# A change to a kernel

A Trainium2 kernel in raw Bass. Each change is traced through the code before it is run; then its result is given, and at the end why.

## The inputs

From the reference program:

~~~python
kernel_name = 'mk_gnn_preln_d4_gnn_r8_49b0ad'
~~~

The reference program's inputs, by name, type and shape:

~~~text
x: float32 [6250, 128]
src: int32 [206250]
dst: int32 [206250]
edge_attr_3: float32 [206250, 3]
edge_weight: float32 [206250]
L0_gnn_W: float32 [128, 128]
L0_gnn_attn_l: float32 [4, 32]
L0_gnn_attn_r: float32 [4, 32]
L0_gnn_bias: float32 [128]
L0_gnn_Wo: float32 [128, 128]
L0_gnn_bo: float32 [128]
L0_gnn_gamma: float32 [128]
L0_gnn_beta: float32 [128]
L1_gnn_weight: float32 [128, 128]
L1_gnn_lin1_w: float32 [128, 128]
L1_gnn_lin1_b: float32 [128]
L1_gnn_lin2_w: float32 [128, 128]
L1_gnn_lin2_b: float32 [128]
L2_gnn_W_up0: float32 [32, 32]
L2_gnn_W_up1: float32 [32, 32]
L2_gnn_mlp_w0: float32 [8, 64]
L2_gnn_mlp_b0: float32 [64]
L2_gnn_mlp_w1: float32 [64, 64]
L2_gnn_mlp_b1: float32 [64]
L2_gnn_mlp_w2: float32 [64, 128]
L2_gnn_mlp_b2: float32 [128]
L2_gnn_W_out0: float32 [64, 32]
L2_gnn_W_out1: float32 [64, 32]
L3_gnn_W: float32 [128, 128]
L3_gnn_bias: float32 [128]
L3_gnn_ln_gamma: float32 [128]
L3_gnn_ln_beta: float32 [128]
~~~

## The kernel

This version passes the check below. Parts that the changes do not touch are left out, as marked.

~~~python
import concourse.bass as bass
from concourse import mybir
from contextlib import ExitStack
import numpy as np
F32, BF16, I32 = mybir.dt.float32, mybir.dt.bfloat16, mybir.dt.int32
ALU = mybir.AluOpType
ACT = mybir.ActivationFunctionType
AX = mybir.AxisListType.X
P = 128
N = 6250
E = 206250
C = 128
H, F = 4, 32
NB = 8
HID = 64
TN = (N + P - 1) // P
NPAD = (TN + 1) * P
TG = 7
U = 4
B0 = 32
PIECE = 8
T = 51 * B0
GROUPS = T // U
# ... lines 24 to 30 stand in the diff
EPS = 1e-5
CI, CJ, CT, CP, CR, CN, C1, CO, CZ, CEND = 0, 128, 256, 384, 385, 386, 387, 388, 516, 645
MARKS = 6 * P
TP = 102
HEADW = B0 + 1
ROWM = 4 * H * HEADW + 4 * B0
# ... lines 37 to 50 left out
        self.eng, self.sem, self.done, self.step, self.per = eng, sem, 0, None, 0
# ... lines 52 to 84 left out
        step(n, n // slots, n % slots)
def uses(total, slots, r):
    return (total - r + slots - 1) // slots
def build(nc, a, out):
    ctx = ExitStack()
    def dram(name, shape, dt=F32):
        return nc.dram_tensor(name, shape, dt, kind="Internal").ap()
    table0 = dram("table0", [NPAD, W0])
    limbs0 = dram("limbs0", [NPAD, 3 * H], BF16)
    table1 = dram("table1", [NPAD, W1])
    table2 = dram("table2", [NPAD, C])
    table3 = dram("table3", [NPAD, C])
    sums1 = [dram(f"sums1_{i}", [NPAD, W1]) for i in range(COPIES)]
    src_f = dram("src_f", [T, P])
    rel_f = dram("rel_f", [T, P])
    edge_marks = dram("edge_marks", [T, MARKS])
    tile_marks = dram("tile_marks", [BATCHES, ROWM])
    basis = dram("basis", [GROUPS * 2 * NB, 2 * P])
    used_sems = []
    with ctx:
        def clear_semaphores():
            with nc.Block() as block:
                @block.gpsimd
                def _(pool):
                    for each in used_sems:
                        pool.sem_clear(each)
            used_sems.clear()
        def alloc(stack):
            def sb(name, shape, dt=F32):
                return stack.enter_context(nc.sbuf_tensor(name, shape, dt))
            def ps(name, shape, dt=F32):
                return stack.enter_context(nc.psum_tensor(name, shape, dt))
            def one_sem(name):
                used_sems.append(stack.enter_context(nc.semaphore(name)))
                return used_sems[-1]
            def sem(name, n=None):
                return one_sem(name) if n is None else [one_sem(f"{name}{i}") for i in range(n)]
            return sb, ps, sem
        sb, _, _ = alloc(ctx)
# ... lines 124 to 129 stand in the diff
        X = sb("X", [P, TN, C])
        HN = sb("HN", [P, NPAD])
        ACC = sb("ACC", [P, 2, NPAD])
        SRC = sb("SRC", [P, T])
        REL = sb("REL", [P, T])
        DINV = sb("DINV", [P, TN])
        RSTD = sb("RSTD", [P, TN])
        D0 = sb("D0", [1, T], I32)
        ident = K[:, CI:CJ]
# ... lines 139 to 146 left out
        def windows(eng, tile):
            _, firsts = nc.values_load_multi_w_load_instructions(
                D0[0:1, bass.ds(tile, U)], engines=(eng.engine,), min_val=0, max_val=N,
                skip_runtime_bounds_check_because="a dst is a node number, and padding edges end at N")
# ... lines 151 to 261 stand in the diff
            with ExitStack() as st:
                sb, ps, sem = alloc(st)
                hnR = None if hn is not None else sb(f"hnR{L}", [P, 2, TG, C])
                turnedR = None if turned is not None else sb(f"turnedR{L}", [P, 2, TG * C])
                junk = sb(f"junk{L}", [P, TG, C])
                mean = sb(f"mean{L}", [P, TN])
                tiny = sb(f"tiny{L}", [P, 1])
                psT = ps(f"psT{L}", [P, 1 if project else 2, 8, C])
                psM = ps(f"psM{L}", [P, 8, C])
                s_chain, s_tiny, s_hn, s_sq, s_std, s_t, s_turned, s_prod, s_done, s_ones, s_out = (sem(f"{n}_j{L}") for n in (
                    "s_chain", "s_tiny", "s_hn", "s_sq", "s_std", "s_t", "s_turned", "s_prod", "s_done", "s_ones", "s_out"))
                def tiles(g):
                    return slice(g * TG, (g + 1) * TG)
                def centred(g):
# ... lines 276 to 279 left out
                with nc.Block() as block:
                    @block.sync
                    def _(sp):
                        load(sp)
                        if width > C:
                            sp.wait_ge(s_ones, 1)
                        for g in range(steps):
                            sp.wait_ge(s_done, g + 1)
                            sp.dma_start(table[g * TG * P:(g + 1) * TG * P, :].rearrange("(t p) c -> p t c", p=P), TAB[:, tiles(g), :]).then_inc(s_out, 16)
                        sp.dma_start(table[TN * P:NPAD, :], TAB[:, 0, :]).then_inc(s_out, 16)
                        sp.wait_ge(s_out, 16 * (steps + 1))
                    if pool is not None:
                        @block.gpsimd
                        def _(gpsimd):
                            pool(gpsimd)
# ... lines 295 to 343 left out
                    def _(pe):
                        def turn(g):
                            pe.wait_ge(s_hn, g + 1)
                            behind = g - (0 if project else 1)
                            if behind > 0:
                                pe.wait_ge(s_turned, behind)
                            for i in range(TG):
                                done = nc.tensor.transpose(psT[:, 0 if project else g % 2, i, :], centred(g)[:, i, :], ident)
                            done.then_inc(s_t, 1)
# ... lines 353 to 368 left out
                                products(g)
                        else:
                            turn(0)
                            for g in range(steps):
# ... lines 373 to 490 stand in the diff
            R = 3
            last = BATCHES - 1
            tail_tiles = EDGE_GROUPS * U - last * B0
            pieces = B0 // PIECE
# ... lines 495 to 500 left out
            target = sb("target0", [P, H, B0])
            hotT = sb("hotT0", [P, 2, PIECE, P], BF16)
            hots = [HN[:, 0:B0 * P].rearrange("p (t e) -> p t e", t=B0), spare[:, 0:B0 * P].rearrange("p (t e) -> p t e", t=B0)]
            marks = spare[:, B0 * P:B0 * P + R * MARKS].rearrange("p (r m) -> p r m", r=R)
            relB = [HN[:, (B0 + q * PIECE) * P:(B0 + (q + 1) * PIECE) * P] for q in range(2)] + [sb(f"relB0{q}", [P, PIECE * P])[:, :] for q in range(2, pieces)]
            rowm = sb("rowm0", [1, R, ROWM])
# ... lines 507 to 520 left out
            share = sb("share0", [1, H])
            spread = sb("spread0", [1, H, F])
            psE = ps("psE0", [P, 512])
            psS = ps("psS0", [R0, 512])
# ... lines 525 to 533 stand in the diff
            s_index = sem("s_index_e0", RI)
            s_erw, s_marks, s_rowm = (sem(n, R) for n in ("s_erw_e0", "s_marks_e0", "s_rowm_e0"))
            s_rel = sem("s_rel_e0", pieces)
            wide = H * HEADW
            def flatten(ap):
                return ap.rearrange("o h t -> o (h t)")
            with nc.Block() as block:
                @block.sync
                def _(sp):
                    def indices(n):
                        if n >= RI:
                            sp.wait_ge(s_rows[n % R], 16 * B0 * ((n - RI) // R + 1))
                        sp.dma_start(index[:, n % RI, :], a["src_batches"][n:n + 1, :, :].rearrange("b p t -> (b p) t")).then_inc(s_index[n % RI], 16)
                    def limbs(n):
                        r = n % R
                        if n >= R:
                            sp.wait_ge(s_turned, pieces * (n - R + 1))
                        for k in range(B0):
                            if k % U == 0:
                                firsts = windows(sp, n * B0 + k)
# ... lines 554 to 565 stand in the diff
                        if n + 2 < BATCHES:
                            indices(n + 2)
                        limbs(n)
                        flags(n)
                        if n % 8 == 7 and n // 8 < COPIES:
                            sp.dma_start(sums1[n // 8].rearrange("(t p) c -> p t c", p=P), K[:, CZ:CEND].unsqueeze(1).to_broadcast([P, NPAD // P, W1])).then_inc(s_clear, 16)
                    for r in range(RI):
                        sp.wait_ge(s_index[r], 16 * uses(BATCHES, RI, r))
                    for r in range(R):
                        sp.wait_ge(s_marks[r], 16 * H * uses(BATCHES, R, r))
                        sp.wait_ge(s_rowm[r], 16 * uses(BATCHES, R, r))
                        sp.wait_ge(s_erw[r], 16 * B0 * uses(BATCHES, R, r))
                @block.gpsimd
                def _(pool):
# ... lines 580 to 593 left out
                def _(act):
                    def fetch(n, q):
                        act.dma_start(relB[q], rel_f[n * B0 + q * PIECE:n * B0 + (q + 1) * PIECE, :].rearrange("t e -> (t e)").unsqueeze(0).to_broadcast([P, PIECE * P])).then_inc(s_rel[q], 16)
                    def one_hotsT(n, q):
                        act.wait_ge(s_rel[q], 16 * n + 16)
                        if n * pieces + q > 1:
                            act.wait_ge(s_turned, n * pieces + (q - 1))
                        nc.scalar.activation(relB[q], relB[q], ACT.Abs, bias=K[:, CN:CN + 1]).then_inc(s_abs, 1)
                        act.wait_ge(s_abs, n * pieces + (q + 1))
                        nc.scalar.activation(hotT[:, q % 2, :, :].rearrange("p t e -> p (t e)"), relB[q], ACT.Relu, bias=K[:, C1:C1 + 1], scale=-1.0).then_inc(s_hotT, 1)
                    def two(n, first):
                        if n < BATCHES:
                            for q in (first, first + 1):
                                one_hotsT(n, q)
                            if n + 1 < BATCHES:
# ... lines 609 to 616 stand in the diff
                    two(0, 2)
                    two(1, 0)
                    for n in range(BATCHES):
                        act.wait_ge(s_peak, n + 1)
                        nc.scalar.activation(decay[:, :], decay[:, :], ACT.Exp).then_inc(s_decay, 1)
                        act.wait_ge(s_shift, n + 1)
                        nc.scalar.activation(weight[:, :], weight[:, :], ACT.Exp).then_inc(s_exp, 1)
                        two(n + 1, 2)
                        two(n + 2, 0)
                    for q in range(pieces):
                        act.wait_ge(s_rel[q], 16 * BATCHES)
# ... lines 628 to 641 stand in the diff
                        cuts, keep, inF, inL, onF, onL = (marks[:, r, i * P:(i + 1) * P] for i in range(6))
                        cuts1 = marks[:, r, 1:P + 1]
                        cutF, keepF, cutB, keepB = (rowm[:, r, i * wide:(i + 1) * wide] for i in range(4))
                        linkF, joinF, linkB, joinB = (rowm[:, r, 4 * wide + i * B0:4 * wide + (i + 1) * B0].unsqueeze(1).to_broadcast([1, H, B0])
                                                      for i in range(4))
                        part = B0 // 4
                        for q in range(4):
                            done = one_hots(hots[s][:, q * part:(q + 1) * part, :], 4 * n + q)
                            if q == 3:
                                done.then_inc(s_hot, 1)
# ... lines 652 to 725 left out
                    for n in range(BATCHES):
                        chunk(n, lambda j: add(n - 1, j))
                    for j in range(J):
# ... lines 729 to 735 stand in the diff
                        r = n % R
                        if q == 0:
                            pe.wait_ge(s_erw[r], 16 * B0 * (n // R) + 16 * B0)
                        pe.wait_ge(s_hotT, n * pieces + (q + 1))
                        for k in range(q * PIECE, (q + 1) * PIECE):
                            done = nc.tensor.matmul(psE[:, k * 3 * H:(k + 1) * 3 * H], hotT[:, q % 2, k % PIECE, :], er[:, r, k, :], start=True, stop=True)
                        done.then_inc(s_turned, 1)
# ... lines 743 to 1262 left out
                        def _(sp):
                            sp.dma_start(index[:, :], a["src_cols"]).then_inc(s_index, 16)
                            def load(n, g, r):
                                sp.wait_ge(s_mid, n + 1)
                                sp.dma_start(base[:, r, :], basis[bass.ds(n * 2 * NB, 2 * NB), :]).then_inc(s_base[r], 16)
                            ring(sp, EDGE_GROUPS, R, load)
                            for r in range(R):
                                sp.wait_ge(s_base[r], 16 * uses(EDGE_GROUPS, R, r))
# ... lines 1271 to 1284 left out
                        def _(act):
                            def silus(n, g, r):
                                act.wait_ge(s_h0, n + 1)
                                nc.scalar.activation(h1[:, :], psA[:, 0, :], ACT.Silu, bias=b01[:, 0:1]).then_inc(s_h1, 1)
                                act.wait_ge(s_h1p, n + 1)
                                nc.scalar.activation(h2[:, r % 2, :], psA[:, 1, :], ACT.Silu, bias=b01[:, 1:2]).then_inc(s_h2, 1)
                            straight(EDGE_GROUPS, R, silus)
# ... lines 1292 to 1435 left out
                    def _(sp):
                        sp.dma_start(index[:, :], a["src_cols"]).then_inc(s_index, 16)
                        for i, name in enumerate(("bias", "ln_gamma", "ln_beta")):
                            sp.dma_start(rowsB[:, i, :], a["L3_gnn_" + name].unsqueeze(0).to_broadcast([P, C])).then_inc(s_rowsB, 16)
                        sp.wait_ge(s_index, 16)
# ... lines 1441 to 1495 left out
                    def _(pe):
                        def sums(n, g, r):
                            pe.wait_ge(s_hot, n + 1)
                            pe.wait_ge(s_rows[r], 16 * U * g + 16 * U)
                            for u in range(U):
                                pe.wait_ge(s_free, n * U + (u + 1))
                                nc.tensor.matmul(psS[:, u, 0:P], rows[:, r, u, :], hot[:, r % 2, u, :], start=True, stop=True).then_inc(s_sum, 1)
                        straight(EDGE_GROUPS, R, sums)
# ... lines 1504 to 1514 left out
                def tiles(g):
                    return slice(g * TG, (g + 1) * TG)
                with nc.Block() as block:
                    @block.sync
                    def _(sp):
                        for g in range(steps):
                            sp.wait_ge(s_sum, g + 1)
                            end = min((g + 1) * TG, TN - 1)
                            sp.dma_start(out[g * TG * P:end * P, :].rearrange("(t p) c -> p t c", p=P), X[:, g * TG:end, :]).then_inc(s_out, 16)
                        sp.dma_start(out[(TN - 1) * P:N, :], X[0:N - (TN - 1) * P, TN - 1, :]).then_inc(s_out, 16)
                        sp.wait_ge(s_out, 16 * (steps + 1))
                    @block.tensor
                    def _(pe):
                        for g in range(steps):
                            if g > 1:
                                pe.wait_ge(s_agg, g - 1)
                            for i in range(TG):
                                at = (g * TG + i) * P
                                done = nc.tensor.transpose(psT[:, g % 2, i, :], ACC[:, 0, at:at + P], ident)
                            done.then_inc(s_turn, 1)
# ... lines 1535 to 1615 left out
~~~

## The check

Each version is built for the chip and then run in the instruction-level simulator with its race detector on. The run must end, and the outputs must be finite and agree with the reference within bounds. A version can fail by a data race, a semaphore race, a deadlock, NaN or inf, wrong values, a read of memory that it has not written, or a refusal by the build. The simulator fills memory that was never written with NaN and refuses most reads of bytes that still belong to an earlier tile.

## Change 1, to the kernel above

~~~diff
--- before.py
+++ after.py
@@ -24,7 +24,7 @@
 EDGE_GROUPS = -(-E // (P * U))
 LOOP = -(-E // (P * U * 2))
 BATCHES = -(-E // (P * B0))
-W0 = 2 * H + C
+W0 = H + C
 W1 = C + 1
 COPIES = U
 BIG = 1e30
@@ -124,6 +124,7 @@
         def pool_sems(name, n):
             return [ctx.enter_context(nc.semaphore(f"{name}{i}")) for i in range(n)]
         s_marked, s_clear = pool_sems("s_marked", 1)[0], pool_sems("s_clear", 1)[0]
+        s_ranked = pool_sems("s_ranked", 1)[0]
         gathered0, scattered1 = pool_sems("gathered0_", 3), pool_sems("scattered1_", U)
         gathered2, gathered3 = pool_sems("gathered2_", 4), pool_sems("gathered3_", 4)
         K = sb("K", [P, CEND])
@@ -151,111 +152,6 @@
             return firsts
         def flat(ap):
             return ap.rearrange("t e -> (t e)").rearrange("(p k) -> p k", p=P)
-        def node_stage(L, width, table, load, n_load, prepare, ones=0, extra=None, scale=None, clear=False, limbs=None):
-            with ExitStack() as st:
-                sb, ps, sem = alloc(st)
-                hn = HN[:, 0:TN * C].rearrange("p (t c) -> p t c", t=TN)
-                TAB = sb(f"TAB{L}", [P, TN, width + ones])
-                sq = TAB[:, :, 0:C]
-                WT = sb(f"WT{L}", [P, width])
-                WX = sb(f"WX{L}", [P, 2 * C])
-                mean = sb(f"mean{L}", [P, TN])
-                var = sb(f"var{L}", [P, TN])
-                turn = sb(f"turn{L}", [P, TG, C])
-                turned = sb(f"turned{L}", [P, TG, C])
-                psT = ps(f"psT{L}", [P, 8, C])
-                psM = ps(f"psM{L}", [P, 8, 2 * C])
-                s_w, s_chain, s_var, s_sqrt, s_rows, s_t, s_ht, s_prod, s_tab, s_done, s_ones, s_out = (sem(f"{n}_{L}") for n in (
-                    "s_w", "s_chain", "s_var", "s_sqrt", "s_rows", "s_t", "s_ht", "s_prod", "s_tab", "s_done", "s_ones", "s_out"))
-                s_clear, s_limbs = sem(f"s_clear_{L}"), sem(f"s_limbs_{L}")
-                if limbs is not None:
-                    LIMB = sb(f"LIMB{L}", [P, TN, 3, H], BF16)
-                    rest = sb(f"rest{L}", [P, TN, H])
-                steps = TN // TG
-                with nc.Block() as block:
-                    @block.sync
-                    def _(sp):
-                        if clear:
-                            sp.wait_ge(s_clear, 1)
-                        load(sp, WT, WX, s_w)
-                        sp.wait_ge(s_w, 16 * n_load)
-                        sp.wait_ge(s_done, steps)
-                        if ones:
-                            sp.wait_ge(s_ones, 1)
-                        sp.dma_start(table[0:TN * P, :].rearrange("(t p) c -> p t c", p=P), TAB[:, :, :]).then_inc(s_out, 16)
-                        sp.dma_start(table[TN * P:NPAD, :], TAB[:, 0, :]).then_inc(s_out, 16)
-                        if limbs is not None:
-                            sp.wait_ge(s_limbs, 1)
-                            sp.dma_start(limbs[0:TN * P, :].rearrange("(t p) c -> p t c", p=P), LIMB[:, :, :, :].rearrange("p t l h -> p t (l h)")).then_inc(s_out, 16)
-                            sp.dma_start(limbs[TN * P:NPAD, :], LIMB[:, 0, :, :].rearrange("p l h -> p (l h)")).then_inc(s_out, 16)
-                        sp.wait_ge(s_out, 32 if limbs is None else 64)
-                    @block.vector
-                    def _(dve):
-                        link = Chain(dve, s_chain)
-                        if clear:
-                            nc.vector.memset(WX[:, :], 0.0).then_inc(s_clear, 1)
-                        dve.wait_ge(s_w, 16 * n_load)
-                        prepare(link, WT, WX)
-                        link(nc.vector.reduce_sum(mean[:, :], X[:, :, :], axis=AX))
-                        link(nc.vector.tensor_scalar(mean[:, :], mean[:, :], 1.0 / C, None, ALU.mult))
-                        link(nc.vector.tensor_tensor(hn, X[:, :, :], mean[:, :].unsqueeze(2).to_broadcast([P, TN, C]), ALU.subtract))
-                        link(nc.vector.tensor_tensor(sq, hn, hn, ALU.mult))
-                        link(nc.vector.reduce_sum(var[:, :], sq, axis=AX))
-                        nc.vector.tensor_scalar(var[:, :], var[:, :], 1.0 / C, EPS, ALU.mult, ALU.add).then_inc(s_var, 1)
-                        dve.wait_ge(s_sqrt, 1)
-                        link(nc.vector.reciprocal(var[:, :], var[:, :]))
-                        link(nc.vector.tensor_tensor(hn, hn, var[:, :].unsqueeze(2).to_broadcast([P, TN, C]), ALU.mult))
-                        if ones:
-                            nc.vector.memset(TAB[:, :, width:width + ones], 1.0).then_inc(s_ones, 1)
-                        nc.vector.tensor_scalar(turn[:, :, :], hn[:, 0:TG, :], 0.0, None, ALU.max).then_inc(s_rows, 1)
-                        def store(at):
-                            if extra is not None:
-                                nc.vector.tensor_copy(extra[:, at, 0:C], psM[:, 0:TG, C:2 * C])
-                                nc.vector.tensor_copy(extra[:, at, C:2 * C], psT[:, 0:TG, :])
-                            if scale is None:
-                                nc.vector.tensor_copy(TAB[:, at, 0:width], psM[:, 0:TG, 0:width]).then_inc(s_done, 1)
-                            else:
-                                nc.vector.tensor_tensor(TAB[:, at, 0:width], psM[:, 0:TG, 0:width],
-                                                        scale[:, at].unsqueeze(2).to_broadcast([P, TG, width]), ALU.mult).then_inc(s_done, 1)
-                        with dve.Fori(0, steps - 1) as g:
-                            dve.wait_ge(s_t, g + 1)
-                            nc.vector.tensor_scalar(turn[:, :, :], hn[:, bass.ds((g + 1) * TG, TG), :], 0.0, None, ALU.max).then_inc(s_rows, 1)
-                            dve.wait_ge(s_prod, g + 1)
-                            store(bass.ds(g * TG, TG))
-                        dve.wait_ge(s_prod, steps)
-                        store(slice((steps - 1) * TG, TN))
-                        if limbs is not None:
-                            dve.wait_ge(s_done, steps)
-                            value = TAB[:, :, width - H:width]
-                            link(nc.vector.tensor_copy(LIMB[:, :, 0, :], value))
-                            link(nc.vector.tensor_tensor(rest[:, :, :], value, LIMB[:, :, 0, :], ALU.subtract))
-                            link(nc.vector.tensor_copy(LIMB[:, :, 1, :], rest[:, :, :]))
-                            link(nc.vector.tensor_tensor(rest[:, :, :], rest[:, :, :], LIMB[:, :, 1, :], ALU.subtract))
-                            nc.vector.tensor_copy(LIMB[:, :, 2, :], rest[:, :, :]).then_inc(s_limbs, 1)
-                    @block.scalar
-                    def _(act):
-                        act.wait_ge(s_var, 1)
-                        nc.scalar.activation(var[:, :], var[:, :], ACT.Sqrt).then_inc(s_sqrt, 1)
-                        with act.Fori(0, steps) as g:
-                            act.wait_ge(s_t, g + 1)
-                            nc.scalar.copy(turned[:, :, :], psT[:, 0:TG, :]).then_inc(s_ht, 1)
-                    @block.tensor
-                    def _(pe):
-                        with pe.Fori(0, steps) as g:
-                            pe.wait_ge(s_rows, g + 1)
-                            for i in range(TG):
-                                last = nc.tensor.transpose(psT[:, i, :], turn[:, i, :], ident)
-                            last.then_inc(s_t, 1)
-                            pe.wait_ge(s_ht, g + 1)
-                            for i in range(TG):
-                                if extra is None:
-                                    last = nc.tensor.matmul(psM[:, i, 0:width], turned[:, i, :], WT[:, :], start=True, stop=True)
-                                else:
-                                    nc.tensor.matmul(psM[:, i, 0:C], turned[:, i, :], WT[:, :], start=True, stop=True)
-                                    nc.tensor.matmul(psM[:, i, C:2 * C], turned[:, i, :], WX[:, 0:C], start=True, stop=True)
-                                    last = nc.tensor.matmul(psT[:, i, :], turned[:, i, :], WX[:, C:2 * C], start=True, stop=True)
-                            last.then_inc(s_prod, 1)
-                            pe.wait_ge(s_done, g + 1)
         def join(L, table, TAB, WT, load, prepare, update, project=None, first=None, pool=None, act_first=None, hn=None, turned=None, scale=None):
             steps, half = TN // TG, 4
             width = TAB.shape[2]
@@ -373,118 +269,210 @@
                                 if g + 1 < steps:
                                     turn(g + 1)
                                 products(g)
-        def load0(sp, WT, WX, s_w):
-            sp.dma_start(WT[:, 0:C], a["L0_gnn_W"]).then_inc(s_w, 16)
-            for i, name in enumerate(("L0_gnn_attn_l", "L0_gnn_attn_r")):
-                row = a[name].rearrange("h f -> (h f)").unsqueeze(0)
-                sp.dma_start(WX[:, i * C:(i + 1) * C], row.to_broadcast([P, C])).then_inc(s_w, 16)
-        def prepare0(link, WT, WX):
-            for i in range(2):
-                part = WX[:, i * C:(i + 1) * C]
-                link(nc.vector.tensor_tensor(part, WT[:, 0:C], part, ALU.mult))
-                link(nc.vector.reduce_sum(WT[:, C + i * H:C + (i + 1) * H], part.rearrange("p (h f) -> p h f", h=H), axis=AX))
-        staged = ExitStack()
-        with staged:
-            sb, ps, sem = alloc(staged)
+        with ExitStack() as st:
+            sb, ps, sem = alloc(st)
             TT = T // TP
+            steps = TN // TG
+            W = W0 + H
+            SLOTS = 3
             src_i = sb("src_i", [P, T], I32)
             src_v = sb("src_v", [P, T])
             rel = sb("rel", [TP, TT, P])
             rowm = sb("rowm", [BATCHES, ROWM])
+            dcol_i = sb("dcol_i", [P, T], I32)
+            scol_i = sb("scol_i", [P, T], I32)
+            first_i = sb("first_i", [P, T], I32)
+            edge_i = sb("edge_i", [TP, TT, P], I32)
+            ends_i = sb("ends_i", [BATCHES, 4, B0], I32)
+            ends = sb("ends", [BATCHES, 4, B0])
+            joins = sb("joins", [BATCHES, 4, B0])
+            first_v = HN[:, 0:T]
+            edge = HN[0:TP, T:T + TT * P].rearrange("p (t e) -> p t e", t=TT)
             marks = ACC[0:TP, :, :].rearrange("p b n -> p (b n)")[:, 0:TT * MARKS].rearrange("p (t k e) -> p t k e", t=TT, k=6)
-            with ExitStack() as st:
-                sb, ps, sem = alloc(st)
-                dcol_i = sb("dcol_i", [P, T], I32)
-                scol_i = sb("scol_i", [P, T], I32)
-                first_i = sb("first_i", [P, T], I32)
-                first_v = HN[:, 0:T]
-                edge_i = sb("edge_i", [TP, TT, P], I32)
-                edge = sb("edge", [TP, TT, P])
-                ends_i = sb("ends_i", [BATCHES, 4, B0], I32)
-                ends = sb("ends", [BATCHES, 4, B0])
-                joins = sb("joins", [BATCHES, 4, B0])
-                s_const, s_in, s_x, s_pad, s_float, s_chain, s_none, s_edge, s_ends, s_rel, s_rowm, s_marks = (sem(n + "_m") for n in (
-                    "s_const", "s_in", "s_x", "s_pad", "s_float", "s_chain", "s_none", "s_edge", "s_ends", "s_rel", "s_rowm", "s_marks"))
-                half = TN // 2
-                with nc.Block() as block:
-                    @block.sync
-                    def _(sp):
-                        sp.dma_start(edge_i[:, :, :], a["dst_rows"].rearrange("(p t) e -> p t e", p=TP)).then_inc(s_edge, 16)
-                        sp.dma_start(X[:, 0:half, :], a["x"][0:half * P, :].rearrange("(t p) c -> p t c", p=P)).then_inc(s_x, 16)
-                        first, last = a["dst_first"], a["dst_last"]
-                        full = (BATCHES - 1) * B0
-                        sp.dma_start(ends_i[:, 0, :], first.rearrange("o (c t) -> (o c) t", t=B0)).then_inc(s_ends, 16)
-                        sp.dma_start(ends_i[:, 1, :], last.rearrange("o (c t) -> (o c) t", t=B0)).then_inc(s_ends, 16)
-                        sp.wait_ge(s_none, 1)
-                        sp.dma_start(ends_i[1:BATCHES, 2, :], last[:, B0 - 1:B0 - 1 + full].rearrange("o (c t) -> (o c) t", t=B0)).then_inc(s_ends, 16)
-                        sp.dma_start(ends_i[0:1, 2, 1:B0], last[:, 0:B0 - 1]).then_inc(s_ends, 16)
-                        sp.dma_start(ends_i[0:BATCHES - 1, 3, :], first[:, 1:1 + full].rearrange("o (c t) -> (o c) t", t=B0)).then_inc(s_ends, 16)
-                        sp.dma_start(ends_i[BATCHES - 1:BATCHES, 3, 0:B0 - 1], first[:, full + 1:T]).then_inc(s_ends, 16)
-                        sp.dma_start(dcol_i[:, :], a["dst_cols"]).then_inc(s_in, 16)
-                        sp.dma_start(first_i[:, :], a["dst_first"].to_broadcast([P, T])).then_inc(s_in, 16)
-                        sp.dma_start(scol_i[:, :], a["src_cols"]).then_inc(s_in, 16)
-                        sp.dma_start(src_i[:, :], flat(a["src_rows"])).then_inc(s_in, 16)
-                        sp.dma_start(D0[:, :], a["dst_first"]).then_inc(s_in, 16)
-                        sp.wait_ge(s_rel, 1)
-                        sp.dma_start(rel_f.rearrange("(p t) e -> p t e", p=TP), rel[:, :, :]).then_inc(s_marked, 16)
-                        sp.wait_ge(s_rowm, 1)
-                        sp.dma_start(tile_marks, rowm[:, :]).then_inc(s_marked, 16)
-                        sp.wait_ge(s_marks, 1)
-                        sp.dma_start(edge_marks.rearrange("(p t) m -> p t m", p=TP), marks.rearrange("p t k e -> p t (k e)")).then_inc(s_marked, 16)
-                        sp.wait_ge(s_float, 1)
-                        sp.dma_start(flat(src_f), src_v[:, :]).then_inc(s_marked, 16)
-                        sp.wait_ge(s_x, 48)
-                        sp.wait_ge(s_const, 16)
-                    @block.scalar
-                    def _(act):
-                        act.dma_start(X[:, half:TN - 1, :], a["x"][half * P:(TN - 1) * P, :].rearrange("(t p) c -> p t c", p=P)).then_inc(s_x, 16)
-                        act.dma_start(K[:, :], a["consts"]).then_inc(s_const, 16)
-                        act.wait_ge(s_pad, 1)
-                        act.dma_start(X[0:N - (TN - 1) * P, TN - 1, :], a["x"][(TN - 1) * P:N, :]).then_inc(s_x, 16)
-                    @block.vector
-                    def _(dve):
-                        link = Chain(dve, s_chain)
-                        def lowered(out_, in_):
-                            return nc.vector.tensor_scalar(out_, in_, -1.0, BIG, ALU.add, ALU.mult)
-                        nc.vector.memset(ends_i[:, 2:4, :], -1).then_inc(s_none, 1)
-                        nc.vector.memset(X[:, TN - 1, :], 0.0).then_inc(s_pad, 1)
-                        link(nc.vector.memset(rowm[:, :], 0.0))
-                        dve.wait_ge(s_edge, 16)
-                        link(nc.vector.tensor_copy(edge[:, :, :], edge_i[:, :, :]))
-                        first = edge[:, :, 0:1].to_broadcast([TP, TT, P])
-                        final = edge[:, :, P - 1:P].to_broadcast([TP, TT, P])
-                        nc.vector.tensor_tensor(rel[:, :, :], edge[:, :, :], first, ALU.subtract).then_inc(s_rel, 1)
-                        nc.vector.memset(marks[:, :, 1, 0:1], 0.0)
-                        nc.vector.tensor_tensor(marks[:, :, 1, 1:P], edge[:, :, 1:P], edge[:, :, 0:P - 1], ALU.is_equal)
-                        nc.vector.tensor_tensor(marks[:, :, 4, :], edge[:, :, :], first, ALU.is_equal)
-                        link(nc.vector.tensor_tensor(marks[:, :, 5, :], edge[:, :, :], final, ALU.is_equal))
-                        lowered(marks[:, :, 0, :], marks[:, :, 1, :])
-                        lowered(marks[:, :, 2:4, :], marks[:, :, 4:6, :]).then_inc(s_marks, 1)
-                        dve.wait_ge(s_ends, 16 * 6)
-                        link(nc.vector.tensor_copy(ends[:, :, :], ends_i[:, :, :]))
-                        pairs = ((1, 2), (0, 2), (0, 3), (1, 3))
-                        for i, (one, two) in enumerate(pairs):
-                            done = nc.vector.tensor_tensor(joins[:, i, :], ends[:, one, :], ends[:, two, :], ALU.is_equal)
-                        link(done)
-                        wide = H * HEADW
-                        for i, at in ((0, 1), (2, 0)):
-                            keep = rowm[:, (i + 1) * wide:(i + 2) * wide].rearrange("c (h t) -> c h t", h=H)
-                            done = nc.vector.tensor_copy(keep[:, :, at:at + B0], joins[:, i, :].unsqueeze(1).to_broadcast([BATCHES, H, B0]))
-                        link(done)
-                        for i in (0, 2):
-                            lowered(rowm[:, i * wide:(i + 1) * wide], rowm[:, (i + 1) * wide:(i + 2) * wide])
-                        for i, j in ((0, 1), (2, 3)):
-                            at = 4 * wide + i * B0
-                            lowered(rowm[:, at:at + B0], joins[:, j, :])
-                            done = nc.vector.tensor_copy(rowm[:, at + B0:at + 2 * B0], joins[:, j, :])
-                        done.then_inc(s_rowm, 1)
-                        dve.wait_ge(s_in, 16 * 5)
-                        nc.vector.tensor_copy(src_v[:, :], src_i[:, :]).then_inc(s_float, 1)
-                        nc.vector.tensor_copy(SRC[:, :], scol_i[:, :])
-                        nc.vector.tensor_copy(REL[:, :], dcol_i[:, :])
-                        link(nc.vector.tensor_copy(first_v, first_i[:, :]))
-                        link(nc.vector.tensor_tensor(REL[:, :], REL[:, :], first_v, ALU.subtract))
-            node_stage(0, W0, table0, load0, 3, prepare0, limbs=limbs0)
+            space = ACC[:, :, :].rearrange("p b n -> p (b n)")
+            centred = space[:, 0:2 * TG * C].rearrange("p (r t c) -> p r t c", r=2, t=TG)
+            turned = space[:, 2 * TG * C:4 * TG * C].rearrange("p (r t c) -> p r t c", r=2, t=TG)
+            junk = space[:, 4 * TG * C:5 * TG * C].rearrange("p (t c) -> p t c", t=TG)
+            TAB = space[:, 5 * TG * C:5 * TG * C + SLOTS * TG * W0].rearrange("p (r t c) -> p r t c", r=SLOTS, t=TG)
+            WT = sb("WT0", [P, W])
+            WX = sb("WX0", [P, 2 * C])
+            mean = sb("mean0", [P, TN])
+            tiny = sb("tiny0", [P, 1])
+            target = sb("target_s", [P, TN, H])
+            rest = sb("rest0", [P, TN, H])
+            LIMB = sb("LIMB0", [P, TN, 3, H], BF16)
+            psT = ps("psT0", [P, 2, 8, C])
+            psM = ps("psM0", [P, 8, 2 * C])
+            (s_const, s_w, s_pad, s_tiny, s_none, s_hn, s_sq, s_std, s_t, s_turned, s_prod, s_done, s_tab, s_limbs, s_out) = (sem(n + "_s") for n in (
+                "s_const", "s_w", "s_pad", "s_tiny", "s_none", "s_hn", "s_sq", "s_std", "s_t", "s_turned", "s_prod", "s_done", "s_tab", "s_limbs", "s_out"))
+            s_in, s_float, s_chain, s_edge, s_ends, s_rel, s_rowm, s_marks, s_small = (sem(n + "_m") for n in (
+                "s_in", "s_float", "s_chain", "s_edge", "s_ends", "s_rel", "s_rowm", "s_marks", "s_small"))
+            s_x = sem("s_x_s", steps)
+            def tiles(g):
+                return slice(g * TG, (g + 1) * TG)
+            with nc.Block() as block:
+                @block.sync
+                def _(sp):
+                    for g in range(steps):
+                        end = min((g + 1) * TG, TN - 1)
+                        sp.dma_start(X[:, g * TG:end, :], a["x"][g * TG * P:end * P, :].rearrange("(t p) c -> p t c", p=P)).then_inc(s_x[g], 16)
+                    sp.wait_ge(s_pad, 1)
+                    sp.dma_start(X[0:N - (TN - 1) * P, TN - 1, :], a["x"][(TN - 1) * P:N, :]).then_inc(s_x[steps - 1], 16)
+                    sp.dma_start(dcol_i[:, :], a["dst_cols"]).then_inc(s_in, 16)
+                    sp.dma_start(first_i[:, :], a["dst_first"].to_broadcast([P, T])).then_inc(s_in, 16)
+                    sp.dma_start(scol_i[:, :], a["src_cols"]).then_inc(s_in, 16)
+                    sp.dma_start(D0[:, :], a["dst_first"]).then_inc(s_in, 16)
+                    for g in range(steps):
+                        sp.wait_ge(s_done, g + 1)
+                        sp.dma_start(table0[g * TG * P:(g + 1) * TG * P, :].rearrange("(t p) c -> p t c", p=P), TAB[:, g % SLOTS, :, :]).then_inc(s_tab, 16)
+                    sp.wait_ge(s_limbs, 1)
+                    sp.dma_start(limbs0[0:TN * P, :].rearrange("(t p) c -> p t c", p=P), LIMB[:, :, :, :].rearrange("p t l h -> p t (l h)")).then_inc(s_out, 16)
+                    sp.dma_start(limbs0[TN * P:NPAD, :], LIMB[:, 0, :, :].rearrange("p l h -> p (l h)")).then_inc(s_out, 16)
+                    sp.wait_ge(s_float, 1)
+                    sp.dma_start(flat(src_f), src_v[:, :]).then_inc(s_small, 16)
+                    sp.wait_ge(s_rel, 1)
+                    sp.dma_start(rel_f.rearrange("(p t) e -> p t e", p=TP), rel[:, :, :]).then_inc(s_ranked, 16)
+                    sp.wait_ge(s_rowm, 1)
+                    sp.dma_start(tile_marks, rowm[:, :]).then_inc(s_small, 16)
+                    sp.wait_ge(s_marks, 1)
+                    sp.dma_start(edge_marks.rearrange("(p t) m -> p t m", p=TP), marks.rearrange("p t k e -> p t (k e)")).then_inc(s_marked, 16)
+                    sp.wait_ge(s_tab, 16 * steps)
+                    sp.wait_ge(s_out, 32)
+                    sp.wait_ge(s_small, 32)
+                    sp.wait_ge(s_ranked, 16)
+                @block.scalar
+                def _(act):
+                    act.dma_start(WT[:, 0:C], a["L0_gnn_W"]).then_inc(s_w, 16)
+                    for i, name in enumerate(("L0_gnn_attn_l", "L0_gnn_attn_r")):
+                        row = a[name].rearrange("h f -> (h f)").unsqueeze(0)
+                        act.dma_start(WX[:, i * C:(i + 1) * C], row.to_broadcast([P, C])).then_inc(s_w, 16)
+                    act.dma_start(K[:, :], a["consts"]).then_inc(s_const, 16)
+                    act.dma_start(edge_i[:, :, :], a["dst_rows"].rearrange("(p t) e -> p t e", p=TP)).then_inc(s_edge, 16)
+                    act.dma_start(src_i[:, :], flat(a["src_rows"])).then_inc(s_in, 16)
+                    first, final = a["dst_first"], a["dst_last"]
+                    full = (BATCHES - 1) * B0
+                    act.dma_start(ends_i[:, 0, :], first.rearrange("o (c t) -> (o c) t", t=B0)).then_inc(s_ends, 16)
+                    act.dma_start(ends_i[:, 1, :], final.rearrange("o (c t) -> (o c) t", t=B0)).then_inc(s_ends, 16)
+                    act.wait_ge(s_none, 1)
+                    act.dma_start(ends_i[1:BATCHES, 2, :], final[:, B0 - 1:B0 - 1 + full].rearrange("o (c t) -> (o c) t", t=B0)).then_inc(s_ends, 16)
+                    act.dma_start(ends_i[0:1, 2, 1:B0], final[:, 0:B0 - 1]).then_inc(s_ends, 16)
+                    act.dma_start(ends_i[0:BATCHES - 1, 3, :], first[:, 1:1 + full].rearrange("o (c t) -> (o c) t", t=B0)).then_inc(s_ends, 16)
+                    act.dma_start(ends_i[BATCHES - 1:BATCHES, 3, 0:B0 - 1], first[:, full + 1:T]).then_inc(s_ends, 16)
+                    act.wait_ge(s_tiny, 1)
+                    for g in range(steps):
+                        act.wait_ge(s_hn, g + 1)
+                        if g:
+                            act.wait_ge(s_std, g)
+                        for i in range(TG):
+                            at = g * TG + i
+                            done = nc.scalar.activation(junk[:, i, :], centred[:, g % 2, i, :], ACT.Square, accum_out=RSTD[:, at:at + 1])
+                        done.then_inc(s_sq, 1)
+                        act.wait_ge(s_t, g + 1)
+                        if g > 1:
+                            act.wait_ge(s_prod, g - 1)
+                        nc.scalar.activation(turned[:, g % 2, :, :], psT[:, g % 2, 0:TG, :], ACT.Relu).then_inc(s_turned, 1)
+                        act.wait_ge(s_sq, g + 1)
+                        nc.scalar.activation(RSTD[:, tiles(g)], RSTD[:, tiles(g)], ACT.Sqrt, bias=tiny[:, 0:1], scale=1.0 / C).then_inc(s_std, 1)
+                @block.vector
+                def _(dve):
+                    link = Chain(dve, s_chain)
+                    def lowered(out_, in_):
+                        return nc.vector.tensor_scalar(out_, in_, -1.0, BIG, ALU.add, ALU.mult)
+                    nc.vector.memset(X[:, TN - 1, :], 0.0).then_inc(s_pad, 1)
+                    nc.vector.memset(ends_i[:, 2:4, :], -1).then_inc(s_none, 1)
+                    nc.vector.memset(tiny[:, :], EPS).then_inc(s_tiny, 1)
+                    link(nc.vector.memset(rowm[:, :], 0.0))
+                    def centre(g):
+                        dve.wait_ge(s_x[g], 32 if g == steps - 1 else 16)
+                        link(nc.vector.reduce_sum(mean[:, tiles(g)], X[:, tiles(g), :], axis=AX))
+                        link(nc.vector.tensor_scalar(mean[:, tiles(g)], mean[:, tiles(g)], 1.0 / C, None, ALU.mult))
+                        if g > 1:
+                            dve.wait_ge(s_t, g - 1)
+                            dve.wait_ge(s_sq, g - 1)
+                        nc.vector.tensor_tensor(centred[:, g % 2, :, :], X[:, tiles(g), :], mean[:, tiles(g)].unsqueeze(2).to_broadcast([P, TG, C]), ALU.subtract).then_inc(s_hn, 1)
+                    def store(g):
+                        dve.wait_ge(s_std, g + 1)
+                        link(nc.vector.reciprocal(RSTD[:, tiles(g)], RSTD[:, tiles(g)]))
+                        dve.wait_ge(s_prod, g + 1)
+                        if g >= SLOTS:
+                            dve.wait_ge(s_tab, 16 * (g - SLOTS + 1))
+                        by = RSTD[:, tiles(g)].unsqueeze(2)
+                        nc.vector.tensor_tensor(target[:, tiles(g), :], psM[:, 0:TG, W0:W], by.to_broadcast([P, TG, H]), ALU.mult)
+                        nc.vector.tensor_tensor(TAB[:, g % SLOTS, :, :], psM[:, 0:TG, 0:W0], by.to_broadcast([P, TG, W0]), ALU.mult).then_inc(s_done, 1)
+                    centre(0)
+                    dve.wait_ge(s_w, 48)
+                    for i in range(2):
+                        part = WX[:, i * C:(i + 1) * C]
+                        link(nc.vector.tensor_tensor(part, WT[:, 0:C], part, ALU.mult))
+                        done = nc.vector.reduce_sum(WT[:, C + i * H:C + (i + 1) * H], part.rearrange("p (h f) -> p h f", h=H), axis=AX)
+                    done.then_inc(s_w, 1)
+                    for g in range(1, steps):
+                        centre(g)
+                        store(g - 1)
+                    store(steps - 1)
+                    dve.wait_ge(s_done, steps)
+                    link(nc.vector.tensor_copy(LIMB[:, :, 0, :], target[:, :, :]))
+                    link(nc.vector.tensor_tensor(rest[:, :, :], target[:, :, :], LIMB[:, :, 0, :], ALU.subtract))
+                    link(nc.vector.tensor_copy(LIMB[:, :, 1, :], rest[:, :, :]))
+                    link(nc.vector.tensor_tensor(rest[:, :, :], rest[:, :, :], LIMB[:, :, 1, :], ALU.subtract))
+                    nc.vector.tensor_copy(LIMB[:, :, 2, :], rest[:, :, :]).then_inc(s_limbs, 1)
+                    dve.wait_ge(s_in, 16 * 5)
+                    nc.vector.tensor_copy(src_v[:, :], src_i[:, :]).then_inc(s_float, 1)
+                    dve.wait_ge(s_edge, 16)
+                    link(nc.vector.tensor_copy(edge, edge_i[:, :, :]))
+                    first = edge[:, :, 0:1].to_broadcast([TP, TT, P])
+                    final = edge[:, :, P - 1:P].to_broadcast([TP, TT, P])
+                    nc.vector.tensor_tensor(rel[:, :, :], edge, first, ALU.subtract).then_inc(s_rel, 1)
+                    dve.wait_ge(s_ends, 16 * 6)
+                    link(nc.vector.tensor_copy(ends[:, :, :], ends_i[:, :, :]))
+                    pairs = ((1, 2), (0, 2), (0, 3), (1, 3))
+                    for i, (one, two) in enumerate(pairs):
+                        done = nc.vector.tensor_tensor(joins[:, i, :], ends[:, one, :], ends[:, two, :], ALU.is_equal)
+                    link(done)
+                    wide = H * HEADW
+                    for i, at in ((0, 1), (2, 0)):
+                        keep = rowm[:, (i + 1) * wide:(i + 2) * wide].rearrange("c (h t) -> c h t", h=H)
+                        done = nc.vector.tensor_copy(keep[:, :, at:at + B0], joins[:, i, :].unsqueeze(1).to_broadcast([BATCHES, H, B0]))
+                    link(done)
+                    for i in (0, 2):
+                        lowered(rowm[:, i * wide:(i + 1) * wide], rowm[:, (i + 1) * wide:(i + 2) * wide])
+                    for i, j in ((0, 1), (2, 3)):
+                        at = 4 * wide + i * B0
+                        lowered(rowm[:, at:at + B0], joins[:, j, :])
+                        done = nc.vector.tensor_copy(rowm[:, at + B0:at + 2 * B0], joins[:, j, :])
+                    done.then_inc(s_rowm, 1)
+                    nc.vector.tensor_copy(SRC[:, :], scol_i[:, :])
+                    nc.vector.tensor_copy(REL[:, :], dcol_i[:, :])
+                    link(nc.vector.tensor_copy(first_v, first_i[:, :]))
+                    link(nc.vector.tensor_tensor(REL[:, :], REL[:, :], first_v, ALU.subtract))
+                    dve.wait_ge(s_tab, 16 * steps)
+                    nc.vector.memset(marks[:, :, 1, 0:1], 0.0)
+                    nc.vector.tensor_tensor(marks[:, :, 1, 1:P], edge[:, :, 1:P], edge[:, :, 0:P - 1], ALU.is_equal)
+                    nc.vector.tensor_tensor(marks[:, :, 4, :], edge, first, ALU.is_equal)
+                    link(nc.vector.tensor_tensor(marks[:, :, 5, :], edge, final, ALU.is_equal))
+                    lowered(marks[:, :, 0, :], marks[:, :, 1, :])
+                    lowered(marks[:, :, 2:4, :], marks[:, :, 4:6, :]).then_inc(s_marks, 1)
+                @block.tensor
+                def _(pe):
+                    pe.wait_ge(s_const, 16)
+                    def turn(g):
+                        pe.wait_ge(s_hn, g + 1)
+                        if g > 1:
+                            pe.wait_ge(s_turned, g - 1)
+                        for i in range(TG):
+                            done = nc.tensor.transpose(psT[:, g % 2, i, :], centred[:, g % 2, i, :], ident)
+                        done.then_inc(s_t, 1)
+                    turn(0)
+                    pe.wait_ge(s_w, 49)
+                    for g in range(steps):
+                        if g + 1 < steps:
+                            turn(g + 1)
+                        pe.wait_ge(s_turned, g + 1)
+                        if g:
+                            pe.wait_ge(s_done, g)
+                        for i in range(TG):
+                            done = nc.tensor.matmul(psM[:, i, 0:W], turned[:, g % 2, i, :], WT[:, :], start=True, stop=True)
+                        done.then_inc(s_prod, 1)
         with ExitStack() as st:
             sb, ps, sem = alloc(st)
             R0 = H * B0
@@ -525,9 +513,9 @@
             psB = ps("psB0", [P, 512])
             psP = ps("psAlpha0", [P, 512])
             psA = ps("psA0", [P, 4, 512])
-            (s_ready, s_hot, s_abs, s_hotT, s_turned, s_score, s_scoreR, s_low, s_tail, s_carry, s_carryC, s_peak, s_decay,
+            (s_hot, s_abs, s_hotT, s_turned, s_score, s_scoreR, s_low, s_tail, s_carry, s_carryC, s_peak, s_decay,
              s_shift, s_exp, s_lowS, s_tailS, s_share, s_cols, s_alpha, s_alphaT, s_msg, s_sum, s_free, s_chain) = (sem(n + "_e0") for n in (
-                 "s_ready", "s_hot", "s_abs", "s_hotT", "s_turned", "s_score", "s_scoreR", "s_low", "s_tail", "s_carry",
+                 "s_hot", "s_abs", "s_hotT", "s_turned", "s_score", "s_scoreR", "s_low", "s_tail", "s_carry",
                  "s_carryC", "s_peak", "s_decay", "s_shift", "s_exp", "s_lowS", "s_tailS", "s_share", "s_cols", "s_alpha",
                  "s_alphaT", "s_msg", "s_sum", "s_free", "s_chain"))
             s_rows = gathered0
@@ -554,12 +542,13 @@
                             sp.dma_start(er[:, r, k, :], limbs0[bass.ds(firsts[k % U], P), :]).then_inc(s_erw[r], 16)
                     def flags(n):
                         r = n % R
+                        if n == 0:
+                            sp.wait_ge(s_marked, 16)
                         if n >= R:
                             sp.wait_ge(s_msg, 4 * (n - R + 1))
                         for h in range(H):
                             sp.dma_start(marks[h * B0:(h + 1) * B0, r, :], edge_marks[n * B0:(n + 1) * B0, :]).then_inc(s_marks[r], 16)
                         sp.dma_start(rowm[:, r, :], tile_marks[n:n + 1, :]).then_inc(s_rowm[r], 16)
-                    sp.wait_ge(s_marked, 64)
                     for n in range(2):
                         indices(n)
                     for n in range(BATCHES):
@@ -609,8 +598,6 @@
                                 act.wait_ge(s_hotT, n * pieces + (first + 2))
                                 for q in (first, first + 1):
                                     fetch(n + 1, q)
-                    act.wait_ge(s_marked, 64)
-                    act.wait_ge(s_ready, 1)
                     for q in range(pieces):
                         fetch(0, q)
                     two(0, 0)
@@ -628,14 +615,13 @@
                 @block.vector
                 def _(dve):
                     link = Chain(dve, s_chain)
-                    dve.wait_ge(s_marked, 64)
+                    dve.wait_ge(s_marked, 16)
                     nc.vector.memset(ACC[:, 0, :], 0.0)
                     nc.vector.memset(tailM[:, :, :], -BIG)
                     nc.vector.memset(headM[:, :, :], -BIG)
                     nc.vector.memset(runS[:, :, :], 0.0)
                     nc.vector.memset(tailS[:, :, :], 0.0)
                     link(nc.vector.memset(headS[:, :, :], 0.0))
-                    dve.sem_inc(s_ready, 1)
                     def chunk(n, between):
                         g, r, s = n // R, n % R, n % 2
                         tiles = tail_tiles if n == last else B0
@@ -729,7 +715,6 @@
                         add(last, j)
                 @block.tensor
                 def _(pe):
-                    pe.wait_ge(s_ready, 1)
                     def turned(n, q):
                         if n >= BATCHES:
                             return
~~~

### Trace

1. Hunks in order.
   - `W0` goes from 136 to 132. It sets the widths of `table0`, `TAB` and the rows gathered later.
   - `s_ranked` is a new long-lived semaphore.
   - `node_stage` is deleted, and with it the write of `table0[TN*P:NPAD]`.
   - The marking block and the node stage become one block. `centred`, `turned`, `junk` and a three-slot `TAB` lie in `ACC`, and `marks` lies in `ACC` too. `first_v` and `edge` lie in `HN`. `psT` now has two slots, and `s_x[7]`, `s_small` and others are new.
   - In the edge stage `s_ready` goes. The `s_marked` waits become 16, in `flags(0)` and on the vector engine. The scalar engine and PE lose their first waits.

2. Space. Printed long-lived buffers: K 2580, X 25088, HN 25600, ACC 51200, SRC, REL and D0 6528 each, DINV and RSTD 392. That gives 124444 bytes. The stage adds src_i and src_v 13056, rel 8192, rowm 2624, three index columns 19584, edge_i 8192, the ends group 1536, WT and WX 1568, mean and tiny 200, target and rest 1568, LIMB 1176. That is 57696, and the total is about 182 KB against about 208 KiB usable. Lines 139 to 146 are left out, but the margin is near 30 KB. PSUM: `psT` is 2*8*128*4 = 8 KiB and `psM` is 8*256*4 = 8 KiB, exactly eight banks.

3. Layout in `ACC`. TG*C = 896. `centred` is 0:1792, `turned` 1792:3584, `junk` 3584:4480, `TAB` 4480:7252. `marks` covers 0:12288 of 12800. Does `marks` overwrite live data? The vector engine first does `dve.wait_ge(s_tab, 16 * steps)`, the full total of 7 DMAs. It has also passed `s_prod` 7 and `s_std` 7 in the last `store`, so `turned`, `junk` and `centred` are finished with. This overlap closes.

4. Columns and values. Is the right attention product stored? i=0 fills WT 128:132 and i=1 fills 132:136. `TAB` takes 0:132 and `target` takes `W0:W` = 132:136, which feeds the limbs. Relu before the positive row scale commutes with it, and the bias `tiny` = EPS with scale 1/C gives sqrt(var + eps). The arithmetic holds.

5. Are unwritten `table0` rows read? Rows 6272 to 6399 are no longer written. Limb windows reach at most 6250+127 = 6377, and `limbs0` is still written up to NPAD. `table0` is gathered by source number. The gather and the input values are not printed, so nothing contrary shows.

6. `s_w` mixes three DMAs of 16 with one vector increment. The vector engine waits for 48, all three landed, then adds 1, and PE waits for 49. Each value needs every increment, so it closes. `s_in` 80, `s_ends` 96, `s_small` 32 and `s_out` 32 are totals too. `s_x[g]` is one semaphore per step, and the last waits for both of its DMAs (32).

7. PE, scalar and vector rings.
   - `centred[g%2]` is rewritten after `s_t` and `s_sq` reach g-1, so both readers of tile g-2 are finished. At g=2 both waits are for 1.
   - `psT[g%2]` occupies two banks per slot, and PE waits `s_turned` g-1.
   - `turned[g%2]` waits `s_prod` g-1.
   - `psM` has one slot. PE waits `s_done` g, raised by the second of two in-order vector reads, so no bank is shared in time.
   - Squares of step g wait `s_std` g before rewriting `junk`, and Sqrt waits `s_sq` g+1.
   These are all counts from one in-order engine, and they hold.

8. Deadlock? For g=0: `centre(0)`, PE turn 0, scalar Square and Relu, vector weights, PE waits 49. `turn(1)` needs `s_hn` 2, and `centre(1)` comes before `store(0)` on the vector queue. Products 0 then free `store(0)`. Middle g=3: `centre(4)` waits `s_t` 3 and `s_sq` 3, already given. The last `turn` is skipped. `s_none` and `s_pad` come before any vector wait. No cycle.

9. The `TAB` ring. The sync engine issues, for g = 0 to 6, after `s_done` g+1:
   `sp.dma_start(table0[...], TAB[:, g % SLOTS, :, :]).then_inc(s_tab, 16)`.
   It has no wait for the previous DMA. The vector engine in `store(g)` does
   `if g >= SLOTS: dve.wait_ge(s_tab, 16 * (g - SLOTS + 1))`.
   At g=3 this waits for 16 before writing slot 0. `store(0)`, `store(1)` and `store(2)` have run, so `s_done` is 3 and DMAs 0, 1 and 2 may all be in flight. Is 16 proof that DMA 0 has read slot 0? DMA 1 completing alone gives 16, or the parts of DMAs 0, 1 and 2 add up to 16. The Trainium skill's DMA page says that when DMAs in flight share a semaphore, a wait for a partial count can pass on a later one's engine completions, and that completion on one queue is not FIFO. It asks for one semaphore per slot in flight.

10. Does another wait order DMA 0 before `store(3)`? `s_prod` 4 comes from PE, which waits `s_const`, `s_hn`, `s_turned`, `s_w` and `s_done`. None follows from `s_tab`. The scalar engine's waits do not depend on `s_tab` either. So nothing closes it. At g=6 the wait is for 64 while DMAs 3, 4 and 5 can be in flight, so the same ambiguity holds to the end of the loop. If the wait passes early, the write into slot 0 also races with DMA 0's read.

11. The edge stage. Can the scalar fetch of `rel_f` start early? The first block's sync engine ends with `s_ranked` 16, and `relB[0]` starts at HN column 4096, past `edge`, which ends at 3680. The marks DMA may still read `ACC`, but the vector memset waits `s_marked` 16 and the ring at `spare` is loaded after `flags(0)` waits for the same value. PE first waits `s_erw` and `s_hotT`. Leftover uses of `s_ready` or 64 would sit in unprinted lines, and none is shown.

12. Weighing. The rest of the rewrite closes on full totals or in-order engine counts. The one wait that different increments can meet is `s_tab` at 16, 32, 48 and 64 in `store(3)` to `store(6)`, with up to three DMAs open. A detector that follows which increments satisfy a wait should report it at `store(3)`. The data race on the `TAB` slot is its consequence, so it ranks second. The forecast is a semaphore race.

Verdict before the run: it fails with a semaphore race (chance of passing: 10 in 100).

### Result

The version failed with a semaphore race.

~~~text
SemaphoreRace: DVE (I-278) waits for semaphore $130 s_tab_s >= 16, which can be met by SP (I-66) (incremented it to 16) and also by SP (I-70) (incremented it to 48): on hardware the wait may pass after either.
~~~

## Trying a fix

Step 9 found it: DVE I-278 is the wait for 16 in `store(3)`; SP I-66 fits DMA 0 and I-70, reaching 48, DMA 2. Each `TAB` slot needs its own semaphore, with both full-total waits split likewise; the other shared DMA counts in this block wait for all that is open.

~~~diff
--- before.py
+++ after.py
@@ -304,9 +304,10 @@
             psT = ps("psT0", [P, 2, 8, C])
             psM = ps("psM0", [P, 8, 2 * C])
-            (s_const, s_w, s_pad, s_tiny, s_none, s_hn, s_sq, s_std, s_t, s_turned, s_prod, s_done, s_tab, s_limbs, s_out) = (sem(n + "_s") for n in (
-                "s_const", "s_w", "s_pad", "s_tiny", "s_none", "s_hn", "s_sq", "s_std", "s_t", "s_turned", "s_prod", "s_done", "s_tab", "s_limbs", "s_out"))
+            (s_const, s_w, s_pad, s_tiny, s_none, s_hn, s_sq, s_std, s_t, s_turned, s_prod, s_done, s_limbs, s_out) = (sem(n + "_s") for n in (
+                "s_const", "s_w", "s_pad", "s_tiny", "s_none", "s_hn", "s_sq", "s_std", "s_t", "s_turned", "s_prod", "s_done", "s_limbs", "s_out"))
             s_in, s_float, s_chain, s_edge, s_ends, s_rel, s_rowm, s_marks, s_small = (sem(n + "_m") for n in (
                 "s_in", "s_float", "s_chain", "s_edge", "s_ends", "s_rel", "s_rowm", "s_marks", "s_small"))
             s_x = sem("s_x_s", steps)
+            s_tab = sem("s_tab_s", SLOTS)
             def tiles(g):
                 return slice(g * TG, (g + 1) * TG)
@@ -325,5 +326,5 @@
                     for g in range(steps):
                         sp.wait_ge(s_done, g + 1)
-                        sp.dma_start(table0[g * TG * P:(g + 1) * TG * P, :].rearrange("(t p) c -> p t c", p=P), TAB[:, g % SLOTS, :, :]).then_inc(s_tab, 16)
+                        sp.dma_start(table0[g * TG * P:(g + 1) * TG * P, :].rearrange("(t p) c -> p t c", p=P), TAB[:, g % SLOTS, :, :]).then_inc(s_tab[g % SLOTS], 16)
                     sp.wait_ge(s_limbs, 1)
                     sp.dma_start(limbs0[0:TN * P, :].rearrange("(t p) c -> p t c", p=P), LIMB[:, :, :, :].rearrange("p t l h -> p t (l h)")).then_inc(s_out, 16)
@@ -337,5 +338,6 @@
                     sp.wait_ge(s_marks, 1)
                     sp.dma_start(edge_marks.rearrange("(p t) m -> p t m", p=TP), marks.rearrange("p t k e -> p t (k e)")).then_inc(s_marked, 16)
-                    sp.wait_ge(s_tab, 16 * steps)
+                    for r in range(SLOTS):
+                        sp.wait_ge(s_tab[r], 16 * uses(steps, SLOTS, r))
                     sp.wait_ge(s_out, 32)
                     sp.wait_ge(s_small, 32)
@@ -396,5 +398,5 @@
                         dve.wait_ge(s_prod, g + 1)
                         if g >= SLOTS:
-                            dve.wait_ge(s_tab, 16 * (g - SLOTS + 1))
+                            dve.wait_ge(s_tab[g % SLOTS], 16 * (g // SLOTS))
                         by = RSTD[:, tiles(g)].unsqueeze(2)
                         nc.vector.tensor_tensor(target[:, tiles(g), :], psM[:, 0:TG, W0:W], by.to_broadcast([P, TG, H]), ALU.mult)
@@ -446,5 +448,6 @@
                     link(nc.vector.tensor_copy(first_v, first_i[:, :]))
                     link(nc.vector.tensor_tensor(REL[:, :], REL[:, :], first_v, ALU.subtract))
-                    dve.wait_ge(s_tab, 16 * steps)
+                    for r in range(SLOTS):
+                        dve.wait_ge(s_tab[r], 16 * uses(steps, SLOTS, r))
                     nc.vector.memset(marks[:, :, 1, 0:1], 0.0)
                     nc.vector.tensor_tensor(marks[:, :, 1, 1:P], edge[:, :, 1:P], edge[:, :, 0:P - 1], ALU.is_equal)
~~~

`store(3)`, `store(4)` and `store(5)` each wait for 16 on their slot, and `store(6)` for 32 on slot 0. The slot's next DMA needs `s_done` from the store behind that wait, so it cannot fill the count. The final totals are 48, 32 and 32, as `uses` gives for seven steps. Two more semaphores are held. The remaining risk is a second fault in the edge stage, where several starting waits went; the printed lines show none. Chance of passing: 84 in 100.

The patched version passed the check.

The run confirms that `s_tab[g % SLOTS]` removes the semaphore race and that no second fault stopped the check; the patched version was not run on a chip. The patch cures the fault: each reuse wait covers only its own slot. The three-slot ring and the overlap of stores with DMAs stay. The two full-total waits were sound and only follow the new list. No hunk was tested alone.

## Why change 1 failed

The deciding rule comes from the Trainium skill's DMA page: when DMAs in flight share a semaphore, a wait for a partial count does not show that the first has finished, since a later DMA's engine completions can fill the count. Before the change `TAB` had no reused slots: one DMA sent it whole after `s_done` reached `steps`, and `s_out` was awaited at its full total. A chip could be harmed: `store(3)` may overwrite slot 0 under DMA 0's read and put wrong rows into `table0` (not run).

The trace in hindsight. Steps 9 and 10 decided it, by the true cause. One false detail is in step 12, "with up to three DMAs open" for `store(3)` to `store(6)`: that holds at `store(3)`. If 16 arrives as parts of DMAs 0, 1 and 2, DMA 3 follows and four can be open at `store(4)`'s wait. Another is in step 9, "DMA 1 completing alone gives 16". These DMAs each cover 128 partitions, so each runs on all 16 engines of the same queue. On each engine DMA 1's increment lands after DMA 0's writes, its increment included. The mixed parts of DMAs 0, 1 and 2, which step 9 also names, are what can make 16 while an engine still reads slot 0.

Step 12's second fault, the slot data race, did not show in the patched version. Step 5 left the gather unseen; the patched version passes, and the patch adds no write of the `table0` rows from `TN * P` on. Step 11 rested on the unprinted placement of `spare`. The space total of 182140 bytes and the other sums recount correctly.

To carry over. When a change streams DMAs out of a ring of buffers, check that no later DMA's increments can fill the count of a reuse wait. A semaphore for each slot gives this when the slot's next DMA is issued only after the wait; a running count on one shared semaphore proves completion when it is the full total of everything that can have been issued on it by then.
